# A change to a kernel

A Trainium2 kernel in raw Bass. Each change is traced through the code before it is run; then its result is given, and at the end why.

## The inputs

The reference program's inputs, by name, type and shape:

~~~text
x: float32 [8, 128, 128]
cond_1024: float32 [8, 128]
ctx_1024: float32 [8, 120, 128]
L0_xcond_w_ada: float32 [128, 1152]
L0_xcond_b_ada: float32 [1152]
L0_xcond_w_qkv: float32 [128, 384]
L0_xcond_b_qkv: float32 [384]
L0_xcond_w_so: float32 [128, 128]
L0_xcond_b_so: float32 [128]
L0_xcond_w_q: float32 [128, 128]
L0_xcond_b_q: float32 [128]
L0_xcond_w_kv: float32 [128, 256]
L0_xcond_b_kv: float32 [256]
L0_xcond_w_co: float32 [128, 128]
L0_xcond_b_co: float32 [128]
L0_xcond_w_m1: float32 [128, 1024]
L0_xcond_b_m1: float32 [1024]
L0_xcond_w_m2: float32 [512, 128]
L0_xcond_b_m2: float32 [128]
L1_xcond_W_mod: float32 [128, 768]
L1_xcond_b_mod: float32 [768]
L1_xcond_W_qkv: float32 [128, 384]
L1_xcond_b_qkv: float32 [384]
L1_xcond_W_proj: float32 [128, 128]
L1_xcond_b_proj: float32 [128]
L1_xcond_W_qc: float32 [128, 128]
L1_xcond_b_qc: float32 [128]
L1_xcond_W_kvc: float32 [128, 256]
L1_xcond_b_kvc: float32 [256]
L1_xcond_W_cproj: float32 [128, 128]
L1_xcond_b_cproj: float32 [128]
L1_xcond_W_mlp1: float32 [128, 512]
L1_xcond_b_mlp1: float32 [512]
L1_xcond_W_mlp2: float32 [512, 128]
L1_xcond_b_mlp2: float32 [128]
L2_xcond_Wq: float32 [128, 128]
L2_xcond_bq: float32 [128]
L2_xcond_Wkv: float32 [128, 256]
L2_xcond_bkv: float32 [256]
L2_xcond_Wp: float32 [128, 128]
L2_xcond_bp: float32 [128]
L2_xcond_Wss_q: float32 [128, 256]
L2_xcond_bss_q: float32 [256]
L2_xcond_Wss_kv: float32 [128, 256]
L2_xcond_bss_kv: float32 [256]
L3_xcond_ln1_w: float32 [256, 128]
L3_xcond_ln1_b: float32 [256]
L3_xcond_ln2_w: float32 [256, 128]
L3_xcond_ln2_b: float32 [256]
L3_xcond_ln3_w: float32 [256, 128]
L3_xcond_ln3_b: float32 [256]
L3_xcond_qkv_w: float32 [384, 128]
L3_xcond_sa_out_w: float32 [128, 128]
L3_xcond_q_w: float32 [128, 128]
L3_xcond_k_w: float32 [128, 128]
L3_xcond_v_w: float32 [128, 128]
L3_xcond_ca_out_w: float32 [128, 128]
L3_xcond_ffn_w1: float32 [512, 128]
L3_xcond_ffn_b1: float32 [512]
L3_xcond_ffn_w2: float32 [128, 512]
L3_xcond_ffn_b2: float32 [128]
~~~

## The kernel

This version passes the check below. Parts that the changes do not touch are left out, as marked.

~~~python
from contextlib import ExitStack
import numpy as np
import concourse.bass as bass
from concourse import mybir
F32 = mybir.dt.float32
BF16 = mybir.dt.bfloat16
ALU = mybir.AluOpType
ACT = mybir.ActivationFunctionType
AX = mybir.AxisListType.X
B, L, C, LC = 8, 128, 128, 120
H = 16
D = C // H
G = 4
J = H // G
SHIFT = 32
# ... lines 16 to 21 stand in the diff
NMOD = len(MODS)
NVEC = 2 * NMOD + GATED
class Blk:
    def __init__(self, kind, name, mod=None, eps=1e-6, windows=1, ctx=None, rope=False, bias=True, gate=None, act=None):
        self.kind, self.name, self.mod, self.eps, self.windows = kind, name, mod, eps, windows
        self.ctx, self.rope, self.bias, self.gate, self.act = ctx, rope, bias, gate, act
        self.attn = kind != "mlp"
        self.keys = LC if ctx is not None else L
BLOCKS = [
    Blk("soft", "sa0", mod=0, windows=2, gate=0),
    Blk("topk", "xa0", mod=1, ctx=0, gate=1),
    Blk("mlp", "ml0", mod=2, gate=2, act=ACT.Silu),
    Blk("soft", "sa1", mod=3, gate=3),
    Blk("soft", "xa1", ctx=1),
# ... lines 36 to 41 left out
NBLK = len(BLOCKS)
BIASED = [n for n, k in enumerate(BLOCKS) if k.bias and k.attn]
# ... lines 44 to 55 left out
for _k in BLOCKS:
    for _w, _n in ((("q", 1), ("k", 1), ("v", 1), ("o", 1)) if _k.attn
                   else (("b1", CH * (2 if _k.act == ACT.Silu else 1)), ("b2", 1))):
        if _k.bias:
# ... lines 60 to 68 stand in the diff
        def sem(name):
            return ctx.enter_context(nc.semaphore(name))
        def sems(name, n=G):
            return [sem(f"{name}{i}") for i in range(n)]
        bank_a = [ctx.enter_context(nc.psum_tensor(f"bank_a{i}", [128, 512], F32)) for i in range(2)]
        bank_b = [ctx.enter_context(nc.psum_tensor(f"bank_b{i}", [128, 512], F32)) for i in range(2)]
        bank_o = ctx.enter_context(nc.psum_tensor("bank_o", [128, 512], F32))
        bank_p = ctx.enter_context(nc.psum_tensor("bank_p", [128, 512], F32))
        bank_f = ctx.enter_context(nc.psum_tensor("bank_f", [128, 512], F32))
# ... lines 78 to 81 left out
        c_sb = sb("c_sb", [128, CTOT])
# ... lines 83 to 86 left out
        mods = sb("mods", [128, NVEC * B])
        bprime = sb("bprime", [128, NBLK])
        gbias = sb("gbias", [128, GATED * B])
# ... lines 90 to 95 left out
        cnorm = sb("cnorm", [LC, 2 * B * C])
        half_neg = sb("half_neg", [128, 2 * B])
        ident = c_sb[:, 0:128]
# ... lines 99 to 106 stand in the diff
        rstd = sb("rstd", [128, 2])
        xn = [sb(f"xn{i}", [128, C]) for i in range(2)]
        ht = [sb(f"ht{i}", [128, L]) for i in range(2)]
        cslot = [sb(f"cslot{i}", [128, LC]) for i in range(2)]
# ... lines 111 to 120 stand in the diff
        mres = sb("mres", [128, H])
        mparts = sb("mparts", [128, 3 * H], BF16)
        mt = sb("mt", [128, L], BF16)
        pt = [sb(f"pt{i}", [128, 512]) for i in range(2)]
        ot = sb("ot", [128, 2 * L])
        rec = sb("rec", [128, H])
# ... lines 127 to 136 left out
        x_in, w_in, small_in, wmod_in, ctx_in = sem("x_in"), sems("w_in", 5), sem("small_in"), sem("wmod_in"), sem("ctx_in")
        silu_c, consts_made, pads_zero, pads_made = sem("silu_c"), sem("consts_made"), sem("pads_zero"), sem("pads_made")
        mods_mm, mods_add, mods_made, bp_mm, bp_made = (
            sem("mods_mm"), sem("mods_add"), sem("mods_made"), sem("bp_mm"), sem("bp_made"))
        gb_made = sem("gb_made")
        c_stat, c_aggr, c_eps, c_rstd, c_norm, c_tr, c_out = (
# ... lines 143 to 151 stand in the diff
        t8_done, tmr_done, t16_done, s3_done, mask_done, p_done = (
            sems("t8_done"), sems("tmr_done"), sems("t16_done"), sems("s3_done"), sems("mask_done"), sems("p_done"))
        b_done, pt_done, pv_done = sems("b_done"), sems("pt_done"), sems("pv_done", G - 1)
        o_done, o_free = sem("o_done"), sem("o_free")
        otn_done, rec_done, on_done, ont_done, ontc_done = (
            sem("otn_done"), sem("rec_done"), sem("on_done"), sem("ont_done"), sem("ontc_done"))
        y_done, yt_done, yb_done, xadd_done = sem("y_done"), sem("yt_done"), sem("yb_done"), sem("xadd_done")
        act_done, hid_done = sem("act_done"), sem("hid_done")
        stored = sem("stored")
        def before(n, *kinds):
# ... lines 162 to 167 stand in the diff
            return before(n, "soft")
        def topk_(n):
            return before(n, "topk")
# ... lines 171 to 176 left out
        class At:
            def __init__(self, eng, n, c, i=None, held=None):
                self.eng, self.n, self.c, self.i, self.held = eng, n, c, i, held
                self.k, self.u = BLOCKS[n], c % 2
            def value(self, scale, add):
                if self.i is None:
                    return scale * self.c + add
                key = (scale, scale * self.c + add)
                if key not in self.held:
                    self.held[key] = self.eng.snap(self.i * (2 * scale) + key[1])
                    self.eng.compute_val(self.held[key])
                return self.held[key]
            def span(self, width, at=0):
                return bass.ds(self.value(width, at), width)
# ... lines 191 to 202 stand in the diff
        def pipeline(eng, step):
# ... lines 204 to 220 stand in the diff
        def bcol(k, what, at=0):
            c = BCOL[k.name, what] + at
            return b_sb[:, c:c + 1]
        def heads4(ap, n):
            return ap.rearrange("p (j n) -> p j n", n=n)
# ... lines 226 to 231 left out
        def _(sp):
# ... lines 233 to 236 left out
            sp.dma_start(wmod_sb[:], wmod).then_inc(wmod_in, 16)
            sp.dma_start(ctx_sb[0][:], ctx_t).then_inc(ctx_in, 16)
            sp.dma_start(ctxn_sb[:].rearrange("p (b c) -> p b c", b=B), ctx_n.rearrange("b s c -> s b c")).then_inc(ctx_in, 16)
            lo = 0
# ... lines 241 to 248 stand in the diff
        @block.gpsimd
        def _(pool):
# ... lines 251 to 256 stand in the diff
                for t in vpad:
                    last = nc.gpsimd.memset(t[:].rearrange("p (g r) -> p g r", g=G)[:, :, 64 * j + 32 + j:64 * j + 33 + j], 1.0)
# ... lines 259 to 274 left out
            def rstd_of(a):
                u = a.u
                a.wait(aggr_done, all_(a.n), carry=(pads_made, 1))
                a.wait(xn_done, all_(a.n), 2, carry=(pads_made, 1))
                nc.gpsimd.tensor_scalar(vareps[:, u:u + 1], mv[:, 2 * u + 1:2 * u + 2], a.k.eps, None, ALU.add).then_inc(eps_done, 1)
                a.wait(eps_done, all_(a.n))
                nc.gpsimd.tensor_tensor(rstd[:, u:u + 1], vareps[:, u:u + 1], half_neg[:, 0:1], ALU.pow).then_inc(rstd_done, 1)
            def context_of(a):
                if a.k.ctx is None:
                    return
                if a.k.ctx and a.first:
                    pool.wait_ge(c_out, 10)
                if a.k.ctx == 0 and a.first:
# ... lines 288 to 308 stand in the diff
                for g in range(G):
                    cols = slice(g * J * LC, (g + 1) * J * LC)
                    a.wait(s3_done[g], topk_(a.n), carry=(pads_made, 1))
                    nc.gpsimd.tensor_scalar(s3[:, cols], s3[:, cols], TAKEN, None, ALU.is_le).then_inc(mask_done[g], 1)
                    a.wait(mask_done[g], topk_(a.n))
# ... lines 314 to 329 stand in the diff
        @block.scalar
        def _(sc):
            sc.dma_start(x_sb[0:L - SHIFT, :].rearrange("p (b c) -> p b c", b=B), x[:, SHIFT:L, :].rearrange("b t c -> t b c")).then_inc(x_in, 16)
            sc.dma_start(x_sb[L - SHIFT:L, :].rearrange("p (b c) -> p b c", b=B), x[:, 0:SHIFT, :].rearrange("b t c -> t b c")).then_inc(x_in, 16)
# ... lines 334 to 349 left out
            def modulate(a):
                a.wait(xnt_done, all_(a.n))
                a.wait(proj_done, all_(a.n), 2)
                if a.k.mod is None:
                    nc.scalar.activation(ht[a.u][:], bank_p[:, 0:L], ACT.Copy).then_inc(ht_done, 1)
# ... lines 355 to 371 stand in the diff
                    for j in range(J):
                        last = nc.scalar.activation(
                            dst[rows, :].rearrange("p (g r) -> p g r", g=G)[:, :, 72 * j:72 * j + D],
                            bank_m[rows, 128:256].rearrange("p (g j d) -> p g j d", g=G, j=J)[:, :, j, :], ACT.Copy)
                last.then_inc(v_done, 1)
# ... lines 377 to 429 left out
            def heads_out(a):
# ... lines 431 to 433 left out
                nc.scalar.activation(ont[:], bank_f[:, 0:L], ACT.Copy).then_inc(ontc_done, 1)
            def branch_out(a):
                if not a.k.attn:
# ... lines 437 to 456 stand in the diff
                if done is not None:
                    branch_out(done)
                if attn:
# ... lines 460 to 465 stand in the diff
            pipeline(sc, step)
        @block.vector
        def _(ve):
# ... lines 469 to 485 left out
            for e in range(2):
                for b in range(B):
                    last = nc.vector.tensor_scalar(
                        cnorm[:, (e * B + b) * C:(e * B + b + 1) * C], ctxn_sb[:, b * C:(b + 1) * C], cmv[:, 2 * b:2 * b + 1],
# ... lines 490 to 499 stand in the diff
                nc.vector.bn_aggr(mv[:, 2 * u:2 * u + 2], stat[:, 6 * u:6 * u + 6]).then_inc(aggr_done, 1)
            def normalise(a):
                u = a.u
                a.wait(rstd_done, all_(a.n))
                a.wait(xnt_done, all_(a.n), 2)
                nc.vector.tensor_scalar(xn[u][:], x_sb[:, a.span(C)], mv[:, 2 * u:2 * u + 1], rstd[:, u:u + 1],
                                        ALU.subtract, ALU.mult).then_inc(xn_done, 1)
            def rotate(a):
                if not (a.k.attn and a.k.rope):
                    return
# ... lines 510 to 516 stand in the diff
                last.then_inc(ropec_done, 1)
                for at, m, c, s in parts:
                    last = nc.vector.tensor_tensor(ropes[:, at:at + m], bank_p[:, 256 + at:256 + at + m], c_sb[:, CCOL[s]:CCOL[s] + m], ALU.mult)
# ... lines 520 to 527 stand in the diff
                a.wait(mparts_done, soft_(a.n), 1)
                nc.vector.tensor_reduce(nmax[:, g * J:(g + 1) * J], heads4(bank_a[g % 2][:, 0:J * n], n), AX, ALU.max,
                                        negate=True).then_inc(a_free[g], 1)
            def split(a):
                base = soft_(a.n)
# ... lines 533 to 566 left out
            def row_stage(a, g):
                if a.k.kind == "soft":
                    maximum(a, g)
                elif a.k.kind == "topk":
                    take_top(a, g)
            def divide(a):
                if not a.k.attn:
                    return
                a.wait(otn_done, attn_(a.n))
# ... lines 576 to 582 stand in the diff
            def add(a):
                a.wait(yb_done, all_(a.n))
                nc.vector.tensor_tensor(x_sb[:, a.span(C)], x_sb[:, a.span(C)], bank_f[:, 0:C], ALU.add).then_inc(xadd_done, 1)
            def hidden_gate(a):
# ... lines 587 to 590 left out
                for c in range(CH):
                    last = nc.vector.scalar_tensor_tensor(
# ... lines 593 to 611 stand in the diff
                if nxt is not None:
                    for g in range(1, G):
                        row_stage(nxt, g)
# ... lines 615 to 634 stand in the diff
            pe.wait_ge(wmod_in, 16)
            pe.wait_ge(silu_c, 1)
            for v in range(NVEC):
                m = v % NMOD if v < 2 * NMOD else v - 2 * NMOD
                src = cond_sb if MODS[m].startswith("L3") else scond_sb
                last = nc.tensor.matmul(bank_p[:, v * B:(v + 1) * B], wmod_sb[:, v * C:(v + 1) * C], src[:], start=True, stop=True)
            last.then_inc(mods_mm, 1)
            for i in range(4):
                if i % 2 == 0:
                    pe.wait_ge(c_norm, i // 2 + 1)
                bank = (bank_b[0], bank_b[1], bank_o, bank_f)[i]
                for r in range(4):
# ... lines 647 to 660 stand in the diff
                if a.first:
                    if a.n and BLOCKS[a.n - 1].attn:
                        pe.wait_ge(qk_done, attn_(a.n))
# ... lines 664 to 670 stand in the diff
                a.wait(ht_done, all_(a.n))
# ... lines 672 to 682 stand in the diff
                        pe.wait_ge(mt_done, soft_(a.n))
                elif k.kind == "soft":
                    a.wait(mt_done, soft_(a.n), 1)
                nc.tensor.matmul(bank_m[0:n, 128:256], src, w(k, "v"), start=True, stop=True).then_inc(proj_done, 1)
            def scores_by_row(a, g):
                u, k = a.u, a.k
# ... lines 689 to 703 stand in the diff
                    return
                a.wait(mparts_done, soft_(a.n), carry=(consts_made, 1))
                a.wait(v_done, attn_(a.n), carry=(consts_made, 1))
                nc.tensor.transpose(bank_m[0:3 * H, 0:L // 2].bitcast(BF16), mparts[:], identb[:]).then_inc(mpt_done, 1)
            def scores_by_key(a, g):
# ... lines 709 to 713 left out
                if k.kind == "topk":
                    a.wait(p_done[g], topk_(a.n))
                    for j in range(J):
                        h = g * J + j
                        last = nc.tensor.transpose(bank[0:LC, j * L:(j + 1) * L], pn[:, h * LC:(h + 1) * LC], ident)
                    last.then_inc(b_done[g], 1)
# ... lines 720 to 740 stand in the diff
                n = k.keys
                q = L // k.windows
                a.wait(pt_done[g], attn_(a.n))
# ... lines 744 to 754 left out
                last.then_inc(pv_done[g] if g < G - 1 else o_done, 1)
            def sums_back(a):
# ... lines 757 to 765 stand in the diff
            def heads_back(a):
                if not a.k.attn:
# ... lines 768 to 770 left out
            def project_out(a):
# ... lines 772 to 774 left out
                nc.tensor.matmul(bank_f[:, 0:L], w(a.k, "o"), ont[:], start=True, stop=True).then_inc(y_done, 1)
            def branch_back(a):
                if a.k.attn:
# ... lines 778 to 784 stand in the diff
                    return
                u, k = a.u, a.k
                a.wait(ht_done, all_(a.n))
# ... lines 788 to 799 left out
            def down(a):
# ... lines 801 to 805 left out
                src = hid[u] if k.act == ACT.Silu else act[u]
                a.wait(o_free, all_(a.n), 1)
# ... lines 808 to 827 stand in the diff
                if done is not None:
# ... lines 829 to 868 stand in the diff
def kernel(**inputs):
    import concourse.bacc as bacc
    from concourse.bass_utils import run_bass_kernel_spmd
    a = {k: np.asarray(v) for k, v in inputs.items()}
    def l0(s): return a["L0_xcond_" + s]
    def l1(s): return a["L1_xcond_" + s]
    def l2(s): return a["L2_xcond_" + s]
    def l3(s): return a["L3_xcond_" + s]
    def cut(m, i): return m[..., i * C:(i + 1) * C]
# ... lines 878 to 882 left out
    wmod = np.concatenate([cut(m[0], i) for m, i in scales + shifts + gates], axis=1)
    bmod = np.stack([cut(m[1], i) for m, i in scales + shifts + gates], axis=1)
# ... lines 885 to 908 stand in the diff
    arrays = {
        "x": a["x"], "cond_t": a["cond_1024"].T, "ctx_n": ctx, "ctx_t": ctx.transpose(2, 0, 1).reshape(C, B * LC),
        "wmod": wmod, "bmod": bmod, "wts": np.concatenate([m for k in BLOCKS for m in w[k.name]], axis=1),
        "bias": np.stack([v for k in BLOCKS for v in bs[k.name]], axis=1), "consts": shape_constants(),
    }
    arrays = {f"in_{k}": np.ascontiguousarray(v) for k, v in arrays.items()}
# ... lines 915 to 920 stand in the diff
~~~

## The check

Each version is built for the chip and then run in the instruction-level simulator with its race detector on. The run must end, and the outputs must be finite and agree with the reference within bounds. A version can fail by a data race, a semaphore race, a deadlock, NaN or inf, wrong values, a read of memory that it has not written, or a refusal by the build. The simulator fills memory that was never written with NaN and refuses most reads of bytes that still belong to an earlier tile. The race detector takes semaphore waits and drains, with what follows from them, as order. Queue order serves between TensorE's matmuls and transposes, except in the row-tile case below; on another engine it does not order a compute instruction's write after an earlier compute instruction's read, whatever the distance. It also counts as data races, when nothing orders them, two engines on one PSUM bank and 32-partition quadrant, reads included; two matmuls from different row tiles of one tiling mode into one bank and quadrant; and two Pool instructions in which different Q7 cores both read or both write the same 16 partitions, the cores being counted from each operand's start partition. A wait on an engine's compute instruction covers its earlier compute instructions. Most reads of SBUF or PSUM bytes last written under another tensor's name are refused, padding included.

## Change 1, to the kernel above

~~~diff
--- before.py
+++ after.py
@@ -16,6 +16,11 @@
 HID = 512
 CH = HID // C
 SCALE = float(D) ** -0.5
+S = H // 2
+R = 2 * D
+PARTS = 3
+Q_SLOTS = [(0, 3, 1), (0, 3, 1), (0, 2, 1)]
+K_SLOTS = [(0, 1, 3), (1, 1, 3), (2, 1, 2)]
 TAKEN = -3.0e38
 MODS = ["L0a", "L0c", "L0m", "L1a", "L1m", "L2q", "L2kv", "L31", "L32", "L33"]
 GATED = 5
@@ -60,9 +65,9 @@
             BCOL[_k.name, _w] = _at
             _at += _n
 BTOT = _at
-CCOL = {"ident": 0, "headmask": 128, "sel": 132, "cos": 148, "sin": 276, "cosc": 404, "sinc": 524, "groupmask": 644}
-CTOT = CCOL["groupmask"] + G
-def build(nc, x, cond_t, ctx_n, ctx_t, wmod, bmod, wts, bias, consts, out):
+CCOL = {"ident": 0, "headmask": 128, "sel": 130, "cos": 146, "sin": 274, "cosc": 402, "sinc": 522}
+CTOT = 642
+def build(nc, x, cond_t, ctx_n, ctx_t, wmod, bmod, wts, bias, consts, out, scratch):
     with ExitStack() as ctx:
         def sb(name, shape, dt=F32):
             return ctx.enter_context(nc.sbuf_tensor(name, shape, dt))
@@ -99,8 +104,7 @@
         identb = sb("identb", [128, 128], BF16)
         selcol = c_sb[:, CCOL["sel"]:CCOL["sel"] + H]
         sel = sb("sel", [128, H * 128], BF16)
-        headmask = c_sb[:, CCOL["headmask"]:CCOL["headmask"] + J]
-        groupmask = c_sb[:, CCOL["groupmask"]:CCOL["groupmask"] + G]
+        headmask = [c_sb[:, CCOL["headmask"] + j:CCOL["headmask"] + j + 1] for j in range(2)]
         stat = sb("stat", [128, 2 * 6])
         mv = sb("mv", [128, 2 * 2])
         vareps = sb("vareps", [128, 2])
@@ -111,10 +115,11 @@
         qk = [sb(f"qk{i}", [128, 2 * L]) for i in range(2)]
         ropec = sb("ropec", [128, 2 * L])
         ropes = sb("ropes", [128, 2 * L])
-        qbd = [sb(f"qbd{i}", [128, J * L]) for i in range(2)]
-        kbd = [sb(f"kbd{i}", [128, J * L]) for i in range(2)]
-        qgr = [sb(f"qgr{i}", [128, G * L]) for i in range(2)]
-        kgr = [sb(f"kgr{i}", [128, G * L]) for i in range(2)]
+        parts = [sb(f"parts{i}", [128, PARTS * 2 * L], BF16) for i in range(2)]
+        pres = sb("pres", [128, 2 * L])
+        qst = [sb(f"qst{i}", [128, S * L], BF16) for i in range(2)]
+        kst = [sb(f"kst{i}", [128, S * L], BF16) for i in range(2)]
+        qbd = [sb(f"qbd{i}", [128, 2 * S * L], BF16) for i in range(2)]
         vpad = [sb(f"vpad{i}", [128, H * 64]) for i in range(2)]
         vwin = [[sb(f"vwin{w}_{i}", [128, H * 64]) for i in range(2)] for w in range(2)]
         nmax = sb("nmax", [128, H])
@@ -143,9 +148,11 @@
             sem("c_stat"), sem("c_aggr"), sem("c_eps"), sem("c_rstd"), sem("c_norm"), sem("c_tr"), sem("c_out"))
         st_done, aggr_done, eps_done, rstd_done, xn_done = (
             sem("st_done"), sem("aggr_done"), sem("eps_done"), sem("rstd_done"), sem("xn_done"))
-        xnt_done, ht_done, proj_done = sem("xnt_done"), sem("ht_done"), sem("proj_done")
+        xnt_done, ht_done, qkp_done, proj_done = sem("xnt_done"), sem("ht_done"), sem("qkp_done"), sem("proj_done")
+        ph_done, pr_done, pm_done, parts_done = sem("ph_done"), sem("pr_done"), sem("pm_done"), sem("parts_done")
+        parts_out, q_in, k_in = sems("parts_out", 2), sems("q_in", 2), sems("k_in", 2)
         ctx_copied, ropec_done, ropes_done = sem("ctx_copied"), sem("ropec_done"), sem("ropes_done")
-        qk_done, v_done, kbd_done, qbd_done = sem("qk_done"), sem("v_done"), sem("kbd_done"), sem("qbd_done")
+        qk_done, v_done, qbd_done = sem("qk_done"), sem("v_done"), sem("qbd_done")
         a_done, a_free = sems("a_done"), sems("a_free")
         m1_done, r1_done, m2_done, mparts_done = sem("m1_done"), sem("r1_done"), sem("m2_done"), sem("mparts_done")
         mpt_done, mt_done = sem("mpt_done"), sem("mt_done")
@@ -162,6 +169,8 @@
             return B * sum(k.kind in kinds for k in BLOCKS[:n])
         def all_(n):
             return B * n
+        def xadd_(n):
+            return all_(n) + 1
         def attn_(n):
             return before(n, "soft", "topk")
         def soft_(n):
@@ -191,12 +200,20 @@
             def one(self, at):
                 return bass.ds(self.value(1, at), 1)
             def wait(self, semaphore, base, back=0, carry=None):
-                if self.i is None and base + self.c + 1 - back <= 0:
-                    return
-                value = self.value(1, base + 1 - back)
+                count = self.count(base, back)
                 if carry and self.i is not None:
                     self.eng.wait_ge(*carry)
-                self.eng.wait_ge(semaphore, value)
+                self.wait_count(semaphore, count)
+            def count(self, base, back=0):
+                return self.value(1, base + 1 - back)
+            def wait_count(self, semaphore, count):
+                if self.i is not None or count > 0:
+                    self.eng.wait_ge(semaphore, count)
+            def wait_dma(self, semaphores, base, dmas, back=0):
+                self.wait_count(semaphores[self.u], self.count_dma(base, dmas, back))
+            def count_dma(self, base, dmas, back=0):
+                unit = 16 * dmas
+                return self.value(unit // 2, unit * (base // 2 + 1 - back // 2) - unit // 2 * self.u)
             @property
             def first(self):
                 return self.i is None and self.c == 0
@@ -204,17 +221,18 @@
             def fixed(n, c):
                 n, c = n + c // B, c % B
                 return At(eng, n, c) if 0 <= n < NBLK else None
-            step(None, None, fixed(0, 0), fixed(0, 1))
+            near = (-1, 0, 1, 2, 3)
+            for c in (-3, -2, -1):
+                step(*(fixed(0, c + d) for d in near))
             for n in range(NBLK):
-                for c in (0, 1):
-                    step(*(fixed(n, c + d) for d in (-1, 0, 1, 2)))
+                step(*(fixed(n, d) for d in near))
                 with eng.Fori(0, 2) as i:
-                    for c in (2, 3):
+                    for c in (1, 2):
                         held = {}
-                        step(*(At(eng, n, c + d, i, held) for d in (-1, 0, 1, 2)))
-                for c in (6, 7):
-                    step(*(fixed(n, c + d) for d in (-1, 0, 1, 2)))
-            step(fixed(NBLK, -1), None, None, None)
+                        step(*(At(eng, n, c + d, i, held) for d in near))
+                for c in (5, 6, 7):
+                    step(*(fixed(n, c + d) for d in near))
+            step(fixed(NBLK, -1), None, None, None, None)
         def w(k, what, n=C, at=0):
             c = WCOL[k.name, what] + at
             return w_sb[:, c:c + n]
@@ -241,8 +259,30 @@
             for s, hi in zip(w_in[1:], WSPLIT[1:]):
                 lo = WSPLIT[w_in.index(s) - 1]
                 sp.dma_start(w_sb[:, lo:hi], wts[:, lo:hi]).then_inc(s, 16)
+            part_of = [scratch[u].rearrange("p q f t -> f (p q) t") for u in range(2)]
+            def parts_to_slots(a):
+                if not a.k.attn:
+                    return
+                u, base = a.u, attn_(a.n)
+                made, used = a.count(base), a.count(base, 2)
+                out, read = a.count_dma(base, 1), a.count_dma(base, len(Q_SLOTS), 2)
+                a.wait_count(parts_done, made)
+                a.wait_count(q_in[u], read)
+                a.wait_count(k_in[u], read)
+                sp.dma_start(part_of[u], parts[u][:].rearrange("f (pq t) -> f pq t", t=L)).then_inc(parts_out[u], 16)
+                a.wait_count(parts_out[u], out)
+                for i, (tensor, slots, sem_in) in enumerate(((qst[u], Q_SLOTS, q_in[u]), (kst[u], K_SLOTS, k_in[u]))):
+                    a.wait_count((qbd_done, b_done[G - 1])[i], used)
+                    at = 0
+                    for first, n, times in slots:
+                        src = scratch[u][first:first + n, i].rearrange("p (r s) t -> p r (s t)", s=S)
+                        if times > 1:
+                            src = src.broadcast_to([times, R, S * L])
+                        sp.dma_start(tensor[at:at + n * times * R, :], src).then_inc(sem_in, 16)
+                        at += n * times * R
+            pipeline(sp, lambda done, now, nxt, aft, far: parts_to_slots(aft) if aft is not None else None)
             for b in range(B):
-                sp.wait_ge(xadd_done, all_(NBLK - 1) + b + 1)
+                sp.wait_ge(xadd_done, xadd_(NBLK - 1) + b + 1)
                 sp.dma_start(out[b, SHIFT:L, :], x_sb[0:L - SHIFT, b * C:(b + 1) * C]).then_inc(stored, 16)
                 sp.dma_start(out[b, 0:SHIFT, :], x_sb[L - SHIFT:L, b * C:(b + 1) * C]).then_inc(stored, 16)
             sp.wait_ge(stored, 2 * 16 * B)
@@ -251,6 +291,8 @@
             for t in vpad + vwin[0] + vwin[1]:
                 nc.gpsimd.memset(t[:], 0.0)
             nc.gpsimd.memset(mt[:], 0.0)
+            for t in qk:
+                nc.gpsimd.memset(t[:], 0.0)
             nc.gpsimd.memset(half_neg[:], -0.5).then_inc(pads_zero, 1)
             pool.wait_ge(pads_zero, 1)
             for j in range(J):
@@ -288,21 +330,6 @@
                     pool.wait_ge(ctx_in, 32)
                 a.wait(proj_done, all_(a.n), 2)
                 nc.gpsimd.tensor_copy(cslot[a.u][:], ctx_sb[a.k.ctx][:, a.span(LC)]).then_inc(ctx_copied, 1)
-            def head_blocks(a):
-                if not a.k.attn:
-                    return
-                u, n = a.u, a.k.keys
-                a.wait(qk_done, attn_(a.n))
-                a.wait(o_done, all_(a.n), 2)
-                def spread(dst, at, m, mask):
-                    return nc.gpsimd.tensor_tensor(
-                        heads4(dst[:, 0:4 * m], m), qk[u][:, None, at:at + m].broadcast_to([128, 4, m]),
-                        mask[:, :, None].broadcast_to([128, 4, m]), ALU.mult)
-                spread(qgr[u], 0, L, groupmask)
-                spread(kbd[u], L, n, headmask).then_inc(kbd_done, 1)
-                if a.k.kind == "soft":
-                    spread(kgr[u], L, n, groupmask)
-                    spread(qbd[u], 0, L, headmask).then_inc(qbd_done, 1)
             def keep_top(a):
                 if a.k.kind != "topk":
                     return
@@ -314,16 +341,10 @@
                     a.wait(a_free[g], attn_(a.n))
                     a.wait(b_done[g], attn_(a.n), 1)
                     nc.gpsimd.tensor_tensor(pn[:, cols], ex[:, cols], s3[:, cols], ALU.mult).then_inc(p_done[g], 1)
-            def step(done, now, nxt, aft):
-                if now is None and nxt is not None:
-                    rstd_of(nxt)
-                    context_of(nxt)
-                if aft is not None:
-                    rstd_of(aft)
-                if nxt is not None:
-                    head_blocks(nxt)
-                if aft is not None:
-                    context_of(aft)
+            def step(done, now, nxt, aft, far):
+                if far is not None:
+                    rstd_of(far)
+                    context_of(far)
                 if nxt is not None:
                     keep_top(nxt)
             pipeline(pool, step)
@@ -355,17 +376,22 @@
                 else:
                     nc.scalar.activation(ht[a.u][:], bank_p[:, 0:L], ACT.Identity, bias=mods[:, a.one((NMOD + a.k.mod) * B)],
                                          scale=mods[:, a.one(a.k.mod * B)]).then_inc(ht_done, 1)
-            def qkv_out(a):
+            def qk_out(a):
+                if not a.k.attn or a.k.rope:
+                    return
+                u, n, k = a.u, a.k.keys, a.k
+                a.wait(qkp_done, attn_(a.n))
+                a.wait(parts_done, attn_(a.n), 2)
+                if a.first and a.n == 0:
+                    sc.wait_ge(pads_made, 1)
+                nc.scalar.activation(qk[u][:, 0:L], bank_p[:, 0:L], ACT.Identity, bias=bcol(k, "q"))
+                nc.scalar.activation(qk[u][:, L:L + n], bank_p[:, L:L + n], ACT.Identity, bias=bcol(k, "k")).then_inc(qk_done, 1)
+            def v_out(a):
                 if not a.k.attn:
                     return
                 u, n, k = a.u, a.k.keys, a.k
                 a.wait(proj_done, all_(a.n))
                 a.wait(o_done, all_(a.n), 2)
-                if a.first and a.n == 0:
-                    sc.wait_ge(pads_made, 1)
-                if not k.rope:
-                    nc.scalar.activation(qk[u][:, 0:L], bank_p[:, 0:L], ACT.Identity, bias=bcol(k, "q"))
-                    nc.scalar.activation(qk[u][:, L:L + n], bank_p[:, L:L + n], ACT.Identity, bias=bcol(k, "k")).then_inc(qk_done, 1)
                 for wd in range(k.windows):
                     rows = slice(64 * wd, 64 * wd + 64) if k.windows == 2 else slice(0, n)
                     dst = vwin[wd][u] if k.windows == 2 else vpad[u]
@@ -437,20 +463,21 @@
                     return
                 a.wait(y_done, attn_(a.n))
                 gated(a, yt[:], bank_f[:, 0:L]).then_inc(yt_done, 1)
-            def step(done, now, nxt, aft):
+            def step(done, now, nxt, aft, far):
                 attn = now is not None and now.k.attn
-                if nxt is not None:
-                    modulate(nxt)
+                if aft is not None:
+                    modulate(aft)
                 if attn:
                     maxima_out(now)
+                if aft is not None:
+                    qk_out(aft)
+                if attn:
                     weights_out(now, 0)
                 if nxt is not None:
-                    qkv_out(nxt)
+                    v_out(nxt)
                 if attn:
                     weights_out(now, 1)
                 if done is not None:
-                    if done.first and done.n == 0:
-                        sc.wait_ge(gb_made, 1)
                     heads_out(done)
                 if attn:
                     weights_out(now, 2)
@@ -460,6 +487,8 @@
                     weights_out(now, 3)
                 if now is not None:
                     result_out(now)
+                    if now.first and now.n == 0:
+                        sc.wait_ge(gb_made, 1)
                 if nxt is not None:
                     top_exp(nxt)
                     hidden_out(nxt)
@@ -490,10 +519,11 @@
                         crstd[:, e * B + b:e * B + b + 1], ALU.subtract, ALU.mult)
                 last.then_inc(c_norm, 1)
             ve.wait_ge(x_in, 32)
+            nc.vector.tensor_copy(rec[:, 0:1], ident[:, 0:1]).then_inc(xadd_done, 1)
             def stats(a):
                 u = a.u
                 if a.n:
-                    a.wait(xadd_done, all_(a.n - 1))
+                    a.wait(xadd_done, xadd_(a.n - 1))
                 a.wait(rstd_done, all_(a.n), 2)
                 nc.vector.bn_stats(stat[:, 6 * u:6 * u + 6], x_sb[:, a.span(C)]).then_inc(st_done, 1)
                 a.wait(st_done, all_(a.n), carry=(x_in, 32))
@@ -510,7 +540,7 @@
                 u, n, base = a.u, a.k.keys, rope_(a.n)
                 parts = [(0, L, "cos", "sin")]
                 parts.append((L, n, "cosc", "sinc") if a.k.ctx is not None else (L, n, "cos", "sin"))
-                a.wait(proj_done, all_(a.n))
+                a.wait(qkp_done, attn_(a.n))
                 a.wait(qk_done, attn_(a.n), 1)
                 for at, m, c, s in parts:
                     last = nc.vector.tensor_tensor(ropec[:, at:at + m], bank_p[:, at:at + m], c_sb[:, CCOL[c]:CCOL[c] + m], ALU.mult)
@@ -520,8 +550,31 @@
                 last.then_inc(ropes_done, 1)
                 a.wait(ropec_done, base)
                 a.wait(ropes_done, base)
-                a.wait(o_done, all_(a.n), 2)
+                a.wait(parts_done, attn_(a.n), 2)
                 nc.vector.tensor_tensor(qk[u][:, 0:L + n], ropec[:, 0:L + n], ropes[:, 0:L + n], ALU.add).then_inc(qk_done, 1)
+            def split_qk(a):
+                if not a.k.attn:
+                    return
+                u, base, n = a.u, attn_(a.n), 2 * L
+                high, middle, low = (parts[u][:, p * n:(p + 1) * n] for p in range(PARTS))
+                a.wait(qk_done, base)
+                a.wait_dma(parts_out, base, 1, 2)
+                nc.vector.tensor_copy(high, qk[u][:]).then_inc(ph_done, 1)
+                a.wait(ph_done, base)
+                nc.vector.tensor_tensor(pres[:], qk[u][:], high, ALU.subtract).then_inc(pr_done, 1)
+                a.wait(pr_done, base)
+                nc.vector.tensor_copy(middle, pres[:]).then_inc(pm_done, 1)
+                a.wait(pm_done, base)
+                nc.vector.tensor_tensor(low, pres[:], middle, ALU.subtract).then_inc(parts_done, 1)
+            def spread(a):
+                if not a.k.attn:
+                    return
+                u = a.u
+                a.wait_dma(q_in, attn_(a.n), len(Q_SLOTS))
+                a.wait(b_done[G - 1], attn_(a.n), 2)
+                for j in range(2):
+                    last = nc.vector.tensor_scalar(qbd[u][:, j * S * L:(j + 1) * S * L], qst[u][:], headmask[j], None, ALU.mult)
+                last.then_inc(qbd_done, 1)
             def maximum(a, g):
                 n = L // a.k.windows if a.k.ctx is None else LC
                 a.wait(a_done[g], attn_(a.n))
@@ -576,7 +629,6 @@
                 f = bank_f[:, 0:4 * 64].rearrange("p (g r) -> p g r", g=G)
                 nc.vector.reciprocal(rec[:].rearrange("p (g j) -> p g j", g=G), f[:, :, 32:36]).then_inc(rec_done, 1)
                 a.wait(rec_done, attn_(a.n))
-                a.wait(ont_done, attn_(a.n), 1)
                 nc.vector.tensor_tensor(
                     on[:].rearrange("p (g j d) -> p g j d", g=G, j=J), f[:, :, 0:32].rearrange("p g (j d) -> p g j d", d=D),
                     rec[:].rearrange("p (g j) -> p g j", g=G)[:, :, :, None].broadcast_to([128, G, J, D]), ALU.mult).then_inc(on_done, 1)
@@ -593,19 +645,34 @@
                         out=hid[u][:, c * L:(c + 1) * L], in0=bank_a[u][:, c * L:(c + 1) * L], scalar=bcol(a.k, "b1", CH + c),
                         in1=act[u][:, c * L:(c + 1) * L], op0=ALU.add, op1=ALU.mult)
                 last.then_inc(hid_done, 1)
-            def step(done, now, nxt, aft):
+            def attention_biases():
+                ve.wait_ge(bp_mm, 1)
+                for i, n in enumerate(BIASED):
+                    nc.vector.tensor_tensor(bprime[:, n:n + 1], bank_f[:, i:i + 1], bcol(BLOCKS[n], "o"), ALU.add)
+                for n, k in enumerate(BLOCKS):
+                    if not k.attn:
+                        last = nc.vector.tensor_copy(bprime[:, n:n + 1], bcol(k, "b2"))
+                last.then_inc(bp_made, 1)
+                ve.wait_ge(bp_made, 1)
+                for n, k in enumerate(BLOCKS):
+                    if k.gate is not None:
+                        gate = mods[:, (2 * NMOD + k.gate) * B:(2 * NMOD + k.gate + 1) * B]
+                        last = nc.vector.tensor_scalar(gbias[:, k.gate * B:(k.gate + 1) * B], gate, bprime[:, n:n + 1], None, ALU.mult)
+                last.then_inc(gb_made, 1)
+            def step(done, now, nxt, aft, far):
+                if now is not None and now.first and now.n == 0:
+                    attention_biases()
                 if done is not None:
                     divide(done)
-                if now is None and nxt is not None:
-                    stats(nxt)
-                    normalise(nxt)
+                if far is not None:
+                    stats(far)
                 if aft is not None:
-                    stats(aft)
+                    rotate(aft)
+                    split_qk(aft)
+                if far is not None:
+                    normalise(far)
                 if nxt is not None:
-                    rotate(nxt)
-                if aft is not None:
-                    normalise(aft)
-                if nxt is not None:
+                    spread(nxt)
                     row_stage(nxt, 0)
                 if done is not None:
                     add(done)
@@ -615,20 +682,6 @@
                     if nxt.k.kind == "soft":
                         split(nxt)
                     hidden_gate(nxt)
-                if now is None and nxt is not None:
-                    ve.wait_ge(bp_mm, 1)
-                    for i, n in enumerate(BIASED):
-                        nc.vector.tensor_tensor(bprime[:, n:n + 1], bank_f[:, i:i + 1], bcol(BLOCKS[n], "o"), ALU.add)
-                    for n, k in enumerate(BLOCKS):
-                        if not k.attn:
-                            last = nc.vector.tensor_copy(bprime[:, n:n + 1], bcol(k, "b2"))
-                    last.then_inc(bp_made, 1)
-                    ve.wait_ge(bp_made, 1)
-                    for n, k in enumerate(BLOCKS):
-                        if k.gate is not None:
-                            gate = mods[:, (2 * NMOD + k.gate) * B:(2 * NMOD + k.gate + 1) * B]
-                            last = nc.vector.tensor_scalar(gbias[:, k.gate * B:(k.gate + 1) * B], gate, bprime[:, n:n + 1], None, ALU.mult)
-                    last.then_inc(gb_made, 1)
             pipeline(ve, step)
         @block.tensor
         def _(pe):
@@ -647,14 +700,17 @@
                     at = (4 * i + r) * C
                     last = nc.tensor.transpose(bank[:, r * LC:(r + 1) * LC], cnorm[:, at:at + C], c_sb[0:LC, 0:LC])
                 last.then_inc(c_tr, 1)
-            for s in w_in:
-                pe.wait_ge(s, 16)
-            pe.wait_ge(c_out, 10)
-            for i, n in enumerate(BIASED):
-                last = nc.tensor.matmul(bank_f[:, i:i + 1], w(BLOCKS[n], "o"), bcol(BLOCKS[n], "v"), start=True, stop=True)
-            last.then_inc(bp_mm, 1)
+            pe.wait_ge(w_in[0], 16)
             pe.wait_ge(mods_made, 1)
             pe.wait_ge(consts_made, 1)
+            def rest_of_setup():
+                for s in w_in[1:]:
+                    pe.wait_ge(s, 16)
+                pe.wait_ge(c_out, 10)
+                for i, n in enumerate(BIASED):
+                    last = nc.tensor.matmul(bank_f[:, i:i + 1], w(BLOCKS[n], "o"), bcol(BLOCKS[n], "v"), start=True, stop=True)
+                last.then_inc(bp_mm, 1)
+                pe.wait_ge(bp_made, 1)
             def transpose_x(a):
                 a.wait(xn_done, all_(a.n))
                 a.wait(ht_done, all_(a.n), 1)
@@ -664,7 +720,7 @@
                 elif a.k.attn:
                     a.wait(qk_done, attn_(a.n), 1)
                 nc.tensor.transpose(bank_p[:, 0:L], xn[a.u][:], ident).then_inc(xnt_done, 1)
-            def project(a):
+            def project_qk(a):
                 if not a.k.attn:
                     return
                 u, k, n = a.u, a.k, a.k.keys
@@ -672,11 +728,17 @@
                 if k.ctx is not None:
                     a.wait(ctx_copied, cross_(a.n))
                 src = cslot[u][:, 0:n] if k.ctx is not None else ht[u][:]
-                nc.tensor.matmul(bank_p[:, 0:L], w(k, "q"), ht[u][:], start=True, stop=True)
-                nc.tensor.matmul(bank_p[:, L:L + n], w(k, "k"), src, start=True, stop=True)
+                last = nc.tensor.matmul(bank_p[:, 0:L], w(k, "q"), ht[u][:], start=True, stop=True)
+                last = nc.tensor.matmul(bank_p[:, L:L + n], w(k, "k"), src, start=True, stop=True)
                 if k.rope:
                     nc.tensor.matmul(bank_p[:, 256:256 + L], w(k, "qr"), ht[u][:], start=True, stop=True)
-                    nc.tensor.matmul(bank_p[:, 384:384 + n], w(k, "kr"), src, start=True, stop=True)
+                    last = nc.tensor.matmul(bank_p[:, 384:384 + n], w(k, "kr"), src, start=True, stop=True)
+                last.then_inc(qkp_done, 1)
+            def project_v(a):
+                if not a.k.attn:
+                    return
+                u, k, n = a.u, a.k, a.k.keys
+                src = cslot[u][:, 0:n] if k.ctx is not None else ht[u][:]
                 a.wait(v_done, attn_(a.n), 1)
                 if a.first:
                     if a.n:
@@ -689,15 +751,18 @@
                 nw = k.windows
                 n = L // nw if k.ctx is None else LC
                 if g == 0:
-                    a.wait(kbd_done, attn_(a.n))
+                    a.wait(qbd_done, attn_(a.n))
+                    a.wait_dma(k_in, attn_(a.n), len(K_SLOTS))
                 if a.first and g == 0 and a.n and BLOCKS[a.n - 1].act == ACT.Silu:
                     pe.wait_ge(hid_done, mlp_(a.n))
                 a.wait(a_free[g - 2], attn_(a.n), 0 if g >= 2 else 1)
                 for wd in range(nw):
-                    out_rows = slice(64 * wd, 64 * wd + 64) if nw == 2 else slice(0, L)
-                    rhs = heads4(kbd[u][:, 0:J * k.keys], k.keys)[:, :, wd * n:(wd + 1) * n]
-                    queries = qgr[u][:, g * L + out_rows.start:g * L + out_rows.stop]
-                    last = nc.tensor.matmul(bank_a[g % 2][out_rows, 0:J * n], queries, rhs, start=True, stop=True)
+                    rows = slice(64 * wd, 64 * wd + 64) if nw == 2 else slice(0, L)
+                    for j in range(J):
+                        s, hj = g * 2 + j // 2, j % 2
+                        last = nc.tensor.matmul(
+                            bank_a[g % 2][rows, j * n:(j + 1) * n], qbd[u][:, (hj * S + s) * L + rows.start:(hj * S + s) * L + rows.stop],
+                            kst[u][:, s * L + wd * n:s * L + wd * n + n], start=True, stop=True)
                 last.then_inc(a_done[g], 1)
             def maxima_in(a):
                 if a.k.kind != "soft":
@@ -720,21 +785,25 @@
                     return
                 nw = k.windows
                 n, q = (L // nw if k.ctx is None else LC), L // nw
-                if g == 0:
-                    a.wait(qbd_done, soft_(a.n))
                 for wd in range(nw):
-                    out_rows = slice(n * wd, n * wd + n)
-                    rhs = heads4(qbd[u][:], L)[:, :, wd * q:(wd + 1) * q]
-                    nc.tensor.matmul(bank[out_rows, 0:J * q], kgr[u][:, g * k.keys + n * wd:g * k.keys + n * wd + n], rhs,
-                                     start=True, stop=False, skip_group_check=True)
+                    for s in (2 * g, 2 * g + 1):
+                        queries = qbd[u][:].rearrange("p (j s t) -> p j s t", j=2, s=S)[:, :, s, wd * q:(wd + 1) * q]
+                        at = s % 2 * 2 * q
+                        nc.tensor.matmul(bank[n * wd:n * wd + n, at:at + 2 * q], kst[u][:, s * L + n * wd:s * L + n * wd + n], queries,
+                                         start=s == 2 * g, stop=False, skip_group_check=True)
+            def less_maxima(a, g):
+                k = a.k
+                if k.kind == "topk":
+                    return
+                nw = k.windows
+                n, q = (L // nw if k.ctx is None else LC), L // nw
                 if g == 0:
                     a.wait(mt_done, soft_(a.n), carry=(consts_made, 1))
                 for wd in range(nw):
-                    out_rows = slice(n * wd, n * wd + n)
                     for j in range(J):
                         h = g * J + j
-                        last = nc.tensor.matmul(bank[out_rows, j * q:(j + 1) * q], sel[:, h * 128:h * 128 + n], mt[:, wd * q:(wd + 1) * q],
-                                                start=False, stop=True, skip_group_check=True)
+                        last = nc.tensor.matmul(bank_b[g % 2][n * wd:n * wd + n, j * q:(j + 1) * q], sel[:, h * 128:h * 128 + n],
+                                                mt[:, wd * q:(wd + 1) * q], start=False, stop=True, skip_group_check=True)
                 last.then_inc(b_done[g], 1)
             def weigh(a, g):
                 u, k = a.u, a.k
@@ -757,9 +826,7 @@
                 if not a.k.attn:
                     return
                 a.wait(o_free, all_(a.n))
-                a.wait(xadd_done, all_(a.n), 1)
-                if a.first and a.n == 0:
-                    pe.wait_ge(bp_made, 1)
+                a.wait(xadd_done, xadd_(a.n), 1)
                 for i in range(2):
                     last = nc.tensor.transpose(bank_f[:, i * L:(i + 1) * L], ot[:, i * L:(i + 1) * L], ident)
                 last.then_inc(otn_done, 1)
@@ -778,7 +845,7 @@
                     a.wait(yt_done, attn_(a.n))
                 else:
                     a.wait(o_free, all_(a.n))
-                    a.wait(xadd_done, all_(a.n), 1)
+                    a.wait(xadd_done, xadd_(a.n), 1)
                 nc.tensor.transpose(bank_f[:, 0:C], yt[:], ident).then_inc(yb_done, 1)
             def hidden(a):
                 if a.k.attn:
@@ -808,20 +875,28 @@
                 for c in range(CH):
                     last = nc.tensor.matmul(bank_o[:, 0:L], w(k, "w2", C, c * C), src[:, c * L:(c + 1) * L], start=(c == 0), stop=(c == CH - 1))
                 last.then_inc(o_done, 1)
-            def step(done, now, nxt, aft):
+            def step(done, now, nxt, aft, far):
                 attn = now is not None and now.k.attn
                 rows = nxt is not None and nxt.k.attn
-                if nxt is not None:
-                    transpose_x(nxt)
+                if aft is not None:
+                    transpose_x(aft)
+                if now is not None and now.first and now.n == 0:
+                    rest_of_setup()
+                if attn:
+                    scores_by_key(now, 0)
                 if done is not None:
                     sums_back(done)
                 if attn:
                     maxima_in(now)
-                    scores_by_key(now, 0)
+                    scores_by_key(now, 1)
+                if aft is not None:
+                    project_qk(aft)
+                if attn:
+                    less_maxima(now, 0)
                 if nxt is not None:
-                    project(nxt)
-                if attn:
-                    scores_by_key(now, 1)
+                    project_v(nxt)
+                if attn:
+                    less_maxima(now, 1)
                     weigh(now, 0)
                 elif now is not None:
                     down(now)
@@ -829,40 +904,47 @@
                     heads_back(done)
                 if attn:
                     scores_by_key(now, 2)
+                    less_maxima(now, 2)
+                if rows:
+                    scores_by_row(nxt, 0)
+                if attn:
                     weigh(now, 1)
                 if done is not None:
                     project_out(done)
+                if rows:
+                    scores_by_row(nxt, 1)
                 if attn:
                     scores_by_key(now, 3)
-                if rows:
-                    scores_by_row(nxt, 0)
-                if attn:
+                    less_maxima(now, 3)
                     weigh(now, 2)
+                early = rows and nxt.k.kind == "soft"
+                if early:
+                    scores_by_row(nxt, 2)
                 if done is not None:
                     branch_back(done)
-                if rows:
-                    scores_by_row(nxt, 1)
                 if attn:
                     weigh(now, 3)
                 if rows:
-                    scores_by_row(nxt, 2)
+                    if not early:
+                        scores_by_row(nxt, 2)
                     scores_by_row(nxt, 3)
                 elif nxt is not None:
                     hidden(nxt)
             pipeline(pe, step)
+FEATURES = np.array([D * (2 * s + r // D) + r % D for r in range(R) for s in range(S)])
 def shape_constants():
     c = np.zeros((128, CTOT), np.float32)
     p = np.arange(128)
     c[:, 0:128] = np.eye(128)
-    c[p, CCOL["headmask"] + p // D % J] = 1.0
-    c[p, CCOL["groupmask"] + p // (D * J)] = 1.0
+    c[p, CCOL["headmask"] + p % R // D] = 1.0
     r = np.arange(3 * H)
     c[r, CCOL["sel"] + r % H] = 1.0
     half = D // 2
     inv = (1.0 / np.float32(10000.0) ** (np.arange(half, dtype=np.float32) / np.float32(half))).astype(np.float32)
-    sign = np.where(p % D < half, -1.0, 1.0).astype(np.float32)[:, None]
+    feature = FEATURES % D
+    sign = np.where(feature < half, -1.0, 1.0).astype(np.float32)[:, None]
     for cs, sn, pos in (("cos", "sin", (np.arange(L) + SHIFT) % L), ("cosc", "sinc", np.arange(LC))):
-        ang = pos.astype(np.float32)[None, :] * inv[p % half][:, None]
+        ang = pos.astype(np.float32)[None, :] * inv[feature % half][:, None]
         c[:, CCOL[cs]:CCOL[cs] + len(pos)] = np.cos(ang)
         c[:, CCOL[sn]:CCOL[sn] + len(pos)] = np.sin(ang) * sign
     return c
@@ -885,24 +967,29 @@
     swap = (np.arange(C) // D) * D + (np.arange(C) + D // 2) % D
     def down(m): return m.reshape(CH, C, C).transpose(1, 0, 2).reshape(C, HID)
     def cols(v): return list(v.reshape(-1, C))
+    def biases(v, n):
+        return [u[FEATURES] if i < n else u for i, u in enumerate(cols(v))]
+    def spread(m, n, extra=slice(None)):
+        return np.concatenate([cut(m, i)[:, extra][:, FEATURES] if i < n else cut(m, i) for i in range(m.shape[1] // C)], axis=1)
+    qkv3 = l3("qkv_w").T
     w = {
-        "sa0": [cut(l0("w_qkv"), 0), cut(l0("w_qkv"), 1), cut(l0("w_qkv"), 2), l0("w_so")],
-        "xa0": [l0("w_q"), l0("w_kv"), l0("w_co")],
+        "sa0": [spread(l0("w_qkv"), 2), l0("w_so")],
+        "xa0": [spread(l0("w_q"), 1), spread(l0("w_kv"), 1), l0("w_co")],
         "ml0": [l0("w_m1"), down(l0("w_m2"))],
-        "sa1": [l1("W_qkv"), l1("W_proj")],
-        "xa1": [l1("W_qc"), l1("W_kvc"), l1("W_cproj")],
+        "sa1": [spread(l1("W_qkv"), 2), l1("W_proj")],
+        "xa1": [spread(l1("W_qc"), 1), spread(l1("W_kvc"), 1), l1("W_cproj")],
         "ml1": [l1("W_mlp1"), down(l1("W_mlp2"))],
-        "xa2": [l2("Wq"), l2("Wkv"), l2("Wp")],
-        "sa3": [cut(l3("qkv_w").T, 0), cut(l3("qkv_w").T, 1), cut(l3("qkv_w").T, 0)[:, swap], cut(l3("qkv_w").T, 1)[:, swap],
-                cut(l3("qkv_w").T, 2), l3("sa_out_w").T],
-        "xa3": [l3("q_w").T, l3("k_w").T, l3("q_w").T[:, swap], l3("k_w").T[:, swap], l3("v_w").T, l3("ca_out_w").T],
+        "xa2": [spread(l2("Wq"), 1), spread(l2("Wkv"), 1), l2("Wp")],
+        "sa3": [spread(qkv3[:, 0:2 * C], 2), spread(qkv3[:, 0:2 * C], 2, swap), cut(qkv3, 2), l3("sa_out_w").T],
+        "xa3": [spread(l3("q_w").T, 1), spread(l3("k_w").T, 1), spread(l3("q_w").T, 1, swap), spread(l3("k_w").T, 1, swap),
+                l3("v_w").T, l3("ca_out_w").T],
         "ml3": [l3("ffn_w1").T, down(l3("ffn_w2").T)],
     }
     bs = {
-        "sa0": cols(l0("b_qkv")) + cols(l0("b_so")), "xa0": cols(l0("b_q")) + cols(l0("b_kv")) + cols(l0("b_co")),
-        "ml0": cols(l0("b_m1")) + cols(l0("b_m2")), "sa1": cols(l1("b_qkv")) + cols(l1("b_proj")),
-        "xa1": cols(l1("b_qc")) + cols(l1("b_kvc")) + cols(l1("b_cproj")), "ml1": cols(l1("b_mlp1")) + cols(l1("b_mlp2")),
-        "xa2": cols(l2("bq")) + cols(l2("bkv")) + cols(l2("bp")), "sa3": [], "xa3": [],
+        "sa0": biases(l0("b_qkv"), 2) + cols(l0("b_so")), "xa0": biases(l0("b_q"), 1) + biases(l0("b_kv"), 1) + cols(l0("b_co")),
+        "ml0": cols(l0("b_m1")) + cols(l0("b_m2")), "sa1": biases(l1("b_qkv"), 2) + cols(l1("b_proj")),
+        "xa1": biases(l1("b_qc"), 1) + biases(l1("b_kvc"), 1) + cols(l1("b_cproj")), "ml1": cols(l1("b_mlp1")) + cols(l1("b_mlp2")),
+        "xa2": biases(l2("bq"), 1) + biases(l2("bkv"), 1) + cols(l2("bp")), "sa3": [], "xa3": [],
         "ml3": cols(l3("ffn_b1")) + cols(l3("ffn_b2")),
     }
     ctx = a["ctx_1024"]
@@ -915,6 +1002,7 @@
     nc = bacc.Bacc("TRN2", target_bir_lowering=False, num_devices=1)
     args = [nc.dram_tensor(k, v.shape, mybir.dt.from_np(v.dtype), kind="ExternalInput").ap() for k, v in arrays.items()]
     args.append(nc.dram_tensor("out_0", (B, L, C), F32, kind="ExternalOutput").ap())
+    args.append(nc.dram_tensor("scratch", (2, PARTS, 2, C, L), BF16, kind="Internal").ap())
     build(nc, *args)
     r = run_bass_kernel_spmd(nc, [arrays], core_ids=[0])
     return r.results[0]["out_0"]
~~~

### Trace

1. Hunks in order.
- Constants: S=8, R=16, PARTS=3, slot lists. `CCOL` shrinks to 642 columns; `build` gains `scratch`; `headmask` becomes two columns.
- Buffers: fp32 `qbd`, `kbd`, `qgr`, `kgr` go. bf16 `parts`, `qst`, `kst`, `qbd` and fp32 `pres` arrive.
- Semaphores: `qkp_done`, `ph/pr/pm/parts_done`, `parts_out`, `q_in`, `k_in`. `kbd_done` goes. `xadd_` adds one.
- `At`: `count`, `wait_count`, `count_dma`. `pipeline` passes five images, with prologue -3..-1 and loop bodies 1, 2.
- SP: `parts_to_slots`. Pool: `qk` memsets added, `head_blocks` removed.
- ScalarE: `qk_out`/`v_out`, moved `gb_made`. VectorE: `split_qk`, `spread`, moved biases, dropped `ont_done` wait.
- TensorE: split projection, bf16 scores, `less_maxima`, new order.
- Host: `FEATURES` permutes q/k weights, biases and rope tables; internal bf16 `scratch`.

2. Pipeline coverage. Prologue c=-3 has far=0; c=-2 has aft=0, far=1; c=-1 has nxt=0, aft=1, far=2. Per block: c=0 gives now=0, far=3. The loop gives now=1,2 then 3,4, with far=4,5 then 6,7. The tail now=5,6,7 has far = next block's 0,1,2. Every image meets each role once. `first` for `done` would be at c=1 inside the loop, where it is False; the two `first` tests on `done` (`gb_made`, `bp_made`) are moved to `now`, at fixed c=0.

3. Zero counts. In the loop `done` starts at c=0, so back=1 in block 0 would count 0. `sums_back` now uses `xadd_`, so the value is 1, met by the added `tensor_copy(rec...)`. The wait in `divide` was dropped. Does `on` then race with the previous `heads_back`? `a.wait(otn_done, ...)` covers TensorE's earlier instructions, and the previous `heads_back` is earlier. Closed. Lines 431 to 433, 768 to 770 and 772 to 774 are left out.

4. DMA counts. For q_in, unit=48. c=0: 24·0+48·1-0=48; c=1: 24+48-24=48; c=2: 96. In the loop with c=3, i=0, back=2: 72+0-24=48, and i adds 48. For block base 8: 48·5=240, after four earlier images per parity. Correct. The Trainium skill's DMA page asks for full multiples and no sharing by in-flight transfers; all three transfers of a set are awaited, and the next set for that parity waits `a.wait_count(q_in[u], read)` first. No partial count can pass.

5. DRAM scratch. The write waits `parts_done` and both previous reads of scratch[u]; the reads wait `parts_out[u]` at full count. `parts[u]` is rewritten only after `a.wait_dma(parts_out, base, 1, 2)`. `qst` overwrite waits `qbd_done` back 2; `kst` waits `b_done[3]` back 2, which follows every TensorE read of it. `qbd` overwrite waits `b_done[3]` back 2. Ordered.

6. Slot shapes. Q rows: parts 0,1,2,0,1,2,0,1; K rows: 0,0,0,1,1,1,2,2; each 8·16=128. Products cover all pairs but 2·2, which is negligible. The source `[3,16,1024]` meets destination `[48,1024]`: element counts agree and the SBUF side steps partitions in dim 0 only. Whether the builder wants equal ranks is not shown; residual risk.

7. `pres` WAR on VectorE. Image a writes `pres` while image a-1's `low` read may be open? Queue order would not serve. The line before is `a.wait(ph_done, base)`, on VectorE's own copy for image a, and a wait covers that engine's earlier instructions, hence `low` of a-1. Closed. `ropec` and `stat` keep their earlier waits.

8. `qk`. Whole-tile read in `split_qk`; context blocks leave columns 248:256 unwritten. `for t in qk: memset` precedes `pads_made`, which ScalarE awaits in `qk_out` at aft=0 of sa0 (no rope). That also precedes `v_out`'s first use of `vwin`. Rewrites wait `parts_done` back 2 on either writer.

9. Index algebra. `scratch` row f=r·8+s; `FEATURES[f]`=8(2s+r//8)+r%8, so slot s holds heads 2s and 2s+1. `headmask` is p%16//8. Row scores: g=1, j=3 gives s=3, hj=1, head 7. Right. Key scores: s=2g writes columns 0:2q, s=2g+1 writes 2q:4q, heads in order. Rope tables use feature%8 and %4; swapped weights apply swap then FEATURES. Biases likewise. CCOL: 130+16=146, 274, 402, 522, 642.

10. PSUM bits. First matmul of a group has start on s==2g, clearing the bank's bits in its quadrants. s=2g+1 with start=False finds clear bits at 2q:4q and overwrites. `less_maxima` then adds. Window 1 lies in quadrants 2,3, so its start clears nothing of window 0. Interleaving g=0 and g=1 uses bank_b[0] and bank_b[1]. Right. Row scores each use start=True without accumulation.

11. bank_p and bank_m. `transpose_x` waits ht_done and qk_done of the prior image, so both the ScalarE reader and the rope reader are finished. `project_qk` waits ht_done. `project_v` waits v_done back 1 and mt_done; `maxima_in` waits v_done. ht[u] reuse: `modulate` waits proj_done back 2, now fired by `project_v`, the last reader. cslot the same.

12. Setup. In the pipeline steps before `rest_of_setup` TensorE touches bank_p, bank_m and bank_a only, not the context banks. It waits only `w_in[0]`, needing sa0's q,k,v; WSPLIT is left out. gbias is first read with done=0 at c=1, after `sc.wait_ge(gb_made, 1)`.

13. Deadlock, one steady step. TensorE transposes aft (normalised last step), scores now, `sums_back` (o_free from last step), `maxima_in`, then `project_qk(aft)` after ScalarE's `modulate`. ScalarE `maxima_out` then `qk_out`. VectorE `divide`, `stats`, `rotate/split_qk(aft)`, `normalise(far)`, `spread(nxt)`; q_in(nxt) needs only last step's SP work, whose kst part waited b_done[3] of done. Then TensorE `scores_by_row(nxt,0)`. Early row 2 waits a_free[0], freed before VectorE's `add(done)`; row 3 needs a_free[1], after `add`, and `branch_back` stands before row 3. For topk, a_free comes from keys freed after `top_exp`, and row 2 stays after `weigh(now,3)`. Pool waits proj_done(nxt) before `keep_top(nxt)`; `project_v(nxt)` needs no Pool work of this step. For ml1 followed by xa2 it waits `hidden(nxt)`, also free of it. No cycle.

14. Legality and space. `tensor_scalar` on bf16 takes an fp32 pointer scalar, which the Trainium skill's VectorE page permits. Matmul operands are both bf16, PSUM fp32. Per partition 16384 bytes leave and 20480 arrive: growth 4 KiB.

15. Final weighing. No fault is found in the printed lines. The riskiest new access is the bf16 slot reload through scratch, closed by `a.wait_count(parts_out[u], out)` and the q_in/k_in counts; the `pres` rewrite is closed by the ph_done wait. Residual risks are the DMA rank mismatch, hidden lines with back=1 waits, and the span of w_in[0]. The forecast is a pass.

Verdict before the run: it passes the check (chance of passing: 80 in 100).

### Result

The version passed the check.

## Why change 1 passed

A near version produced NaN or inf:

~~~text
NonfiniteError: dt.float32@bank_b0_set:[[512, 120], [1, 512]]_acted has 120 nonfinite elements, 0.1953125%
~~~

From that version to this one (the hunks that bear on the fault; 5 others are left out):

~~~diff
--- before.py
+++ after.py
@@ -790,5 +791,5 @@
                         at = s % 2 * 2 * q
                         nc.tensor.matmul(bank[n * wd:n * wd + n, at:at + 2 * q], kst[u][:, s * L + n * wd:s * L + n * wd + n], queries,
-                                         start=True, stop=False, skip_group_check=True)
+                                         start=s == 2 * g, stop=False, skip_group_check=True)
             def less_maxima(a, g):
                 k = a.k
~~~

It holds because `scores_by_key` writes two slots into one bank and `less_maxima` then adds the negated maxima. The easiest place to break was the start flag.

The deciding rule is the Trainium skill's PSUM page. A first matmul with `first_mm` clears the has-written bits of the whole 2 KiB bank in the quadrants it writes. A matmul without it adds where the bit is set and overwrites where it is clear.

`start=s == 2 * g` lets only the even slot clear. The odd slot finds its bits clear, overwrites columns 2q to 4q, and leaves the bits of 0 to 2q set. Both halves then accept the addition. With two windows, the second starts at partition 64, in other quadrants, so its start spares the first.

The near version had `start=True` for both. The odd slot's start cleared the bits of columns 0 to 2q, so the `start=False` matmuls in `less_maxima` replaced those scores with the bare maxima term.

The message reports the activation of `bank_b0` with 120 rows of 512 columns. 120 bad elements of 61440 is 0.1953125%. With `LC` = 120 keys this is likely one query column of a soft cross block: every key holds the same unbalanced term, and its exponential overflows. The 5 other hunks that differ are not printed here, so the column rests on the start flag alone.

On a chip. No chip run of this version is shown, and a pass in the simulator leaves that open.

The trace in hindsight. Step 10 decided it. It found that the even slot clears, the odd slot overwrites, `less_maxima` adds, and the second window's start lies in other quadrants. The space sum of step 14 recounts to 16384 bytes out and 20480 in, and the counts of step 4 (48, 48, 96, 240) are right.

The pass settles, for the build and the simulator, step 6's doubt over the DMA ranks, step 12's over the span of `w_in[0]`, and the hidden back=1 waits that step 15 names. The last two points rested on left-out lines, as did the topk order in step 13.

To carry over. When several matmuls fill column ranges of one PSUM bank under a start flag and later matmuls still have to add to them, check that, until those additions are done, only the first one of them issued in that bank and quadrant carries the start flag, and that no other matmul with a start flag and no 1- or 2-byte transpose writes to that bank and quadrant.
